# A change to a kernel

A Trainium2 kernel in Tile for eight cores. Each change is traced through the code before it is run; then its result is given, and at the end why.

## The inputs

From the reference program:

~~~python
kernel_name = 'mk_audio_tower_d2_tok_audfeat512_r4_1dc763'
~~~

The reference program's inputs, by name, type and shape, before any split over the cores:

~~~text
x: bfloat16 [64, 256, 64]
L0_tok_weight: bfloat16 [128, 192]
L0_tok_bias: bfloat16 [1, 128]
L0_attn_W_v: bfloat16 [128, 128]
L0_attn_W_theta: bfloat16 [128, 128]
L0_ffn_Wq: bfloat16 [1024, 128]
L0_ffn_bq: bfloat16 [1024]
L0_ffn_keys: bfloat16 [8, 2, 128, 64]
L0_ffn_w_down_embed: bfloat16 [16384, 128]
L0_ffn_w_up_embed: bfloat16 [16384, 128]
L1_attn_Wq: bfloat16 [128, 512]
L1_attn_Wk: bfloat16 [128, 512]
L1_attn_Wv: bfloat16 [128, 512]
L1_attn_Wo: bfloat16 [512, 128]
L1_attn_bo: bfloat16 [128]
L1_ffn_attn_w: bfloat16 [128, 1]
L1_ffn_attn_b: bfloat16 [1]
L1_ffn_gate_w: bfloat16 [128, 8]
L1_ffn_gate_b: bfloat16 [8]
L1_ffn_w1: bfloat16 [8, 128, 512]
L1_ffn_b1: bfloat16 [8, 512]
L1_ffn_w2: bfloat16 [8, 512, 128]
L1_ffn_b2: bfloat16 [8, 128]
~~~

## The kernel

This version passes the check below. Parts that the changes do not touch are left out, as marked.

~~~python
import numpy as np
import ml_dtypes
import concourse.bass as bass
import concourse.tile as tile
from concourse import mybir
BF = mybir.dt.bfloat16
F32 = mybir.dt.float32
I32 = mybir.dt.int32
U32 = mybir.dt.uint32
ALU = mybir.AluOpType
ACTF = mybir.ActivationFunctionType
AX = mybir.AxisListType
PSUM = bass.MemoryType.PSUM
DRAM = bass.MemoryType.DRAM
B, S, D = 8, 85, 128
N = B * S
HALF = 4 * S
CP, CH = 12, 8
DT = [(0, 106), (106, 106), (212, 106), (318, 108)]
GT = [(425, 128), (552, 128)]
DEND = 425
GXB = 108 * 128 * 2
GROUPS = [(5, 8), (0, 5)]
POSTS = [(5, 8), (2, 5), (0, 2)]
SETS = [(2, 8), (0, 2)]
GMAX = 5 * S
TX = 108
def input_shard_spec():
    return {"x": (("core_a", "core_b", "hbm"), None, None)}
class K:
    def __init__(self, tc, ins, outs):
        self.tc, self.nc, self.ins, self.outs = tc, tc.nc, ins, outs
    def const(self, arr, dt, name, back=False):
        nc = self.nc
        t = self.wt(list(arr.shape), dt, name) if back else self.wp.tile(list(arr.shape), dt, name=name)
        src = nc.inline_tensor(arr, name="c_" + name)
        eng = nc.sync if back else nc.scalar
        eng.dma_start(out=t[:], in_=src[tuple(slice(None) for _ in arr.shape)])
        return t
    def pin(self):
        self.nc.scalar.preload_act_table_set("natural_log_exp_and_others")
    def bankpair(self):
        return self.psX.tile([128, 2, 512], F32, name="px2")
    def bank(self, dt=F32):
        return self.psM.tile([128, 512 if dt == F32 else 1024], dt, name="pm")
    def sbank(self, dt=F32):
        return self.bank(dt) if self.side_m else self.bankc(dt)
    def scratch(self, dt=F32):
        return self.psY.tile([128, 512 if dt == F32 else 1024], dt, name="py")
    def bankc(self, dt=F32):
        return self.psC.tile([128, 512 if dt == F32 else 1024], dt, name="pc")
    def layernorm(self, h, out, lo, hi):
        nc = self.nc
        n = hi - lo
        hb = self.lp.tile([128, GMAX], BF, name="ln_hb")
# ... lines 56 to 60 left out
        xc = self.lp.tile([128, GMAX], F32, name="ln_xc")
        nc.vector.tensor_tensor(out=xc[:, 0:n], in0=h[:, lo:hi], in1=mp[:, 0:n], op=ALU.subtract)
        yield 1
        sq = self.lp.tile([128, GMAX], BF, name="ln_hb")
# ... lines 65 to 69 left out
        rs = self.lp.tile([128, GMAX], F32, name="ln_rs")
# ... lines 71 to 75 left out
    def run(self):
        tc, nc, ins = self.tc, self.nc, self.ins
        from contextlib import ExitStack
        with ExitStack() as es:
            P = lambda **k: es.enter_context(tc.tile_pool(**k))
            T = dict(reuse_waits="tile")
# ... lines 82 to 91 left out
            with ExitStack() as ds:
                D = lambda **k: ds.enter_context(tc.tile_pool(**k))
# ... lines 94 to 107 left out
            with tc.tile_pool(name="bw", bufs=1, **T) as self.bw, tc.tile_pool(name="bs", bufs=4, **T) as self.sp, tc.tile_pool(name="bs2", bufs=2, **T) as self.sq, ExitStack() as pst:
# ... lines 109 to 111 left out
    def bwt(self, shape, dt, name):
        return self.bw.tile(shape, dt, name=name)
    def wt(self, shape, dt, name):
        size = int(np.prod(shape[1:])) * (2 if dt == BF else 4)
        t = self.wa.tile(shape, dt, name=name, offset=self.wo)
        self.wo += (size + 31) // 32 * 32
        assert self.wo <= 32768
        return t
    def fa(self, shape, dt, name):
        size = int(np.prod(shape[1:])) * (2 if dt == BF else 4)
        t = self.ap.tile(shape, dt, name=name, offset=self.fo)
        self.fo += (size + 31) // 32 * 32
        assert self.fo <= GXB
        return t
    def at(self, shape, dt, name, off):
        return self.ap.tile(shape, dt, name=name, offset=off)
    def step(self):
        live = []
        for c in self.live:
            if next(c, None) is not None:
                live.append(c)
        self.live = live
        if self.gchunks and self.gpos <= self.clock and not self.live:
            self.start_chunk()
    def start_chunk(self):
        c = self.gather_chunk(*self.gchunks.pop(0))
        next(c)
        self.live.append(c)
        self.gpos += 7.8
    def flush(self, n):
        while self.gchunks and self.gchunks[0][0] < n:
            self.clock = max(self.clock, self.gpos)
            self.step()
        while self.live:
            self.step()
    def psum(self, stack, tag, x, m, c, y=0):
        for n, b in (("psX", x), ("psM", m), ("psC", c), ("psY", y)):
            if b:
                setattr(self, n, stack.enter_context(self.tc.tile_pool(name=n + tag, bufs=b, space=PSUM, reuse_waits="tile")))
    def setup(self):
# ... lines 152 to 165 left out
        self.onesd = wp.tile([128, 128], BF, name="onesd")
        nc.vector.memset(self.onesd[:], 1.0 / 128)
        self.ones = wp.tile([128, GMAX], BF, name="ones")
        nc.vector.memset(self.ones[:], 1.0)
        self.eps = wp.tile([128, 1], F32, name="eps")
# ... lines 171 to 177 left out
        self.codes = wp.tile([128, 128], I32, name="codes")
        nc.gpsimd.iota(self.codes[:], [[1, 128]], base=0, channel_multiplier=0)
        self.identf = self.const(np.eye(128).astype(np.float32), F32, "identf")
        self.wdn, self.wu = [], self.pw.tile([128, 128, 128], BF, name="wu")
# ... lines 182 to 189 left out
        self.awk = wp.tile([128, 512], BF, name="awk")
        self.xn1 = wp.tile([128, N], BF, name="xn1")
        self.ek0 = wp.tile([128, 4, 3 * S], BF, name="ek0")
        self.table = self.dp.tile([16384, 256], BF, name="table")
        self.iota = self.pw.tile([128, 128, CP], BF, name="iota")
        nc.gpsimd.iota(self.iota[:], [[1, 128], [0, CP]], base=0, channel_multiplier=0, allow_small_or_imprecise_dtypes=True)
    def load_back(self):
        nc, ins = self.nc, self.ins
        bf = ml_dtypes.bfloat16
        def row(name, n, src):
            t = self.wt([1, n], BF, name=name)
            nc.sync.dma_start(out=t[:], in_=src)
            return t
# ... lines 203 to 227 left out
        nc.sync.dma_start(out=self.w1[:], in_=ins["L1_ffn_w1"].rearrange("e d h -> d e h"))
        self.w2 = self.wt([128, 32, 128], BF, name="w2")
        nc.sync.dma_start(out=self.w2[:], in_=ins["L1_ffn_w2"].rearrange("e (c p) o -> p (e c) o", p=128))
        self.gbb = self.wt([128, 8], F32, "gbb")
        self.awb = self.wt([128, 128], BF, "awb")
        self.fabr = self.wt([1, 128], BF, "fabr")
        self.xn2 = self.wt([128, N], BF, "xn2")
        self.gates = self.wt([128, 8, 2], F32, "gates")
        self.pick = self.wt([128, 8, 2], U32, "pick")
    def back_weights(self):
        nc = self.nc
        pa = self.bank()
        nc.tensor.matmul(pa[:, 0:128], self.faw[:], self.ones[0:1, 0:128], start=True, stop=True)
        nc.vector.tensor_copy(out=self.awb[:], in_=pa[:, 0:128])
        nc.vector.tensor_copy(out=self.fabr[:], in_=self.fab[:].to_broadcast([1, 128]))
        nc.tensor.matmul(pa[:, 128:136], self.ones[0:1, 0:128], self.fgb[:], start=True, stop=True)
        nc.vector.tensor_copy(out=self.gbb[:], in_=pa[:, 128:136])
    def front_weights(self):
# ... lines 246 to 257 left out
        self.h = self.wp.tile([128, N], F32, name="h")
        self.q = self.wp.tile([128, N], BF, name="q")
# ... lines 260 to 262 left out
    def front(self, hf):
# ... lines 264 to 281 left out
        for _ in self.layernorm(h, xn, lo, hi):
# ... lines 283 to 297 left out
        for j in range(4):
# ... lines 299 to 301 left out
            nc.tensor.matmul(o, kv[:, j, :], xn[:, b * S:b * S + S], start=False, stop=True)
        nc.vector.tensor_tensor(out=h[:, lo:hi], in0=h[:, lo:hi], in1=po[:, 0:HALF], op=ALU.add)
        yield
        for _ in self.layernorm(h, q, lo, hi):
            yield
        yield
    def peer_weights(self):
# ... lines 309 to 318 left out
        M = self.pw.tile([128, 8, 2, 128], BF, name="M")
        bias = self.pw.tile([1, 8, 2, 128], BF, name="bias")
# ... lines 321 to 339 left out
    def build_tables(self):
        nc = self.nc
        tv = self.table[:, :].rearrange("(i j) (s d) -> i j s d", j=128, s=2)
        self.wdT = self.wa.tile([128, 128, 128], BF, name="wdT", offset=0)
        for c in range(8):
            js = slice(c * 16, c * 16 + 16)
            il = self.at([128, 16, 2, 128], BF, "il%d" % (c % 2), GXB + 32768 + 8192 * (c % 2))
            nc.gpsimd.tensor_copy(out=il[:, :, 0, :], in_=self.wdn[c][:])
            nc.gpsimd.tensor_copy(out=il[:, :, 1, :], in_=self.wu[:, js, :])
            nc.gpsimd.dma_start(out=tv[:, js, :, :], in_=il[:])
        nc.sync.dma_start(out=self.awk[:], in_=self.ins["L1_attn_Wk"][:, :])
    def wdt_unit(self, c):
        nc = self.nc
        pt = self.psX.tile([128, 2048], BF, name="px2")
        for j in range(16):
            nc.tensor.transpose(pt[:, j * 128:(j + 1) * 128], self.wdn[c][:, j, :], self.identb[:])
        dst, src = self.wdT[:, c * 16:c * 16 + 16, :], pt[:].rearrange("p (a b) -> p a b", b=128)
        if c % 2:
            nc.scalar.copy(dst, src)
        else:
            nc.vector.tensor_copy(out=dst, in_=src)
    def route(self, n0, T, ex):
        nc, sp = self.nc, self.sp
        Mf = self.M[:].rearrange("d h c e -> d (h c e)")
        bf = self.bias[:].rearrange("d h c e -> d (h c e)")
        v = sp.tile([128, 8, 2, 8], F32, name="v16")
        def scores(j):
            ps = self.scratch()
            nc.tensor.matmul(ps[0:T, :], self.q[:, n0:n0 + T], Mf[:, j * 512:(j + 1) * 512], start=True, stop=False)
            nc.tensor.matmul(ps[0:T, :], self.ones[0:1, 0:T], bf[:, j * 512:(j + 1) * 512], start=False, stop=True)
            return ps
        nxt = scores(0)
        for j in range(4):
            yield 1
            ps = nxt
            sc = sp.tile([128, 4, 128], I32, name="sc")
            nc.vector.scalar_tensor_tensor(out=sc[0:T], in0=ps[0:T, :].bitcast(I32).rearrange("p (a b) -> p a b", a=4), scalar=-128, in1=self.codes[0:T].unsqueeze(1).to_broadcast([T, 4, 128]), op0=ALU.bitwise_and, op1=ALU.bitwise_or)
            for g in range(4):
                nc.vector.max(out=v[0:T, j * 2 + g // 2, g % 2, :], in_=sc[0:T, g, :].bitcast(F32))
            if j < 3:
                nxt = scores(j + 1)
        yield 1
        c1 = sp.tile([128, 8, 8], I32, name="c1")
        c2 = sp.tile([128, 8, 8], I32, name="c2")
        nc.vector.tensor_scalar(out=c1[0:T], in0=v[0:T, :, 0, :].bitcast(I32), scalar1=127, scalar2=7, op0=ALU.bitwise_and, op1=ALU.logical_shift_left)
        nc.vector.tensor_scalar(out=c2[0:T], in0=v[0:T, :, 1, :].bitcast(I32), scalar1=127, scalar2=None, op0=ALU.bitwise_and)
        sm = sp.tile([128, 8, 20], F32, name="sm")
        cc = sp.tile([128, 8, 20], I32, name="cc")
        for (a0, na, nb, o) in ((0, 1, 8, 0), (1, 1, 4, 8), (2, 2, 2, 12), (4, 4, 1, 16)):
            shp = [T, 8, na, nb]
            def bc(ap_a, ap_b):
                return ap_a.unsqueeze(3).to_broadcast(shp), ap_b.unsqueeze(2).to_broadcast(shp)
            if na == 1:
                A = lambda t: t.to_broadcast([T, 8, nb])
                sa, sb = v[0:T, :, 0, a0:a0 + 1].to_broadcast([T, 8, nb]), v[0:T, :, 1, 0:nb]
                ca, cb = c1[0:T, :, a0:a0 + 1].to_broadcast([T, 8, nb]), c2[0:T, :, 0:nb]
                so, co = sm[0:T, :, o:o + nb], cc[0:T, :, o:o + nb]
            elif nb == 1:
                sa, sb = v[0:T, :, 0, a0:a0 + na], v[0:T, :, 1, 0:1].to_broadcast([T, 8, na])
                ca, cb = c1[0:T, :, a0:a0 + na], c2[0:T, :, 0:1].to_broadcast([T, 8, na])
                so, co = sm[0:T, :, o:o + na], cc[0:T, :, o:o + na]
            else:
                sa, sb = bc(v[0:T, :, 0, a0:a0 + na], v[0:T, :, 1, 0:nb])
                ca, cb = bc(c1[0:T, :, a0:a0 + na], c2[0:T, :, 0:nb])
                so = sm[0:T, :, o:o + 4].rearrange("p h (a b) -> p h a b", a=na)
                co = cc[0:T, :, o:o + 4].rearrange("p h (a b) -> p h a b", a=na)
            nc.vector.tensor_tensor(out=so, in0=sa, in1=sb, op=ALU.add)
            nc.vector.tensor_tensor(out=co, in0=ca, in1=cb, op=ALU.bitwise_or)
        nc.vector.scalar_tensor_tensor(out=sm[0:T].bitcast(I32), in0=sm[0:T].bitcast(I32), scalar=-16384, in1=cc[0:T], op0=ALU.bitwise_and, op1=ALU.bitwise_or)
        yield 1
        top = sp.tile([128, 8, 8], F32, name="top")
        for hh in range(8):
            nc.vector.max(out=top[0:T, hh, :], in_=sm[0:T, hh, :])
        code = self.ip.tile([128, 8, 8], I32, name="code%d" % n0)
        nc.vector.tensor_scalar(out=code[0:T], in0=top[0:T].bitcast(I32), scalar1=16383, scalar2=None, op0=ALU.bitwise_and)
        nc.vector.tensor_scalar(out=top[0:T].bitcast(I32), in0=top[0:T].bitcast(I32), scalar1=-16384, scalar2=8192, op0=ALU.bitwise_and, op1=ALU.bitwise_or)
        nc.vector.tensor_tensor(out=ex[0:T], in0=top[0:T], in1=top[0:T, :, 0:1].to_broadcast([T, 8, 8]), op=ALU.subtract)
        self.code = code
    def soft(self, name, n):
        nc = self.nc
        ex = self.ip.tile([128, n, 8, 8], F32, name="ex" + name)
        nc.gpsimd.memset(ex[:], 0.0)
        return ex
    def softmax(self, ex, n):
        nc = self.nc
        nc.scalar.activation(out=ex[:], in_=ex[:], func=ACTF.Exp)
        es = self.sp.tile([128, n, 8], F32, name="es%d" % n)
        nc.vector.tensor_reduce(out=es[:], in_=ex[:], axis=AX.X, op=ALU.add)
        nc.vector.reciprocal(out=es[:], in_=es[:])
        wt = self.sp.tile([128, n, 64], BF, name="wt%d" % n)
        nc.vector.tensor_tensor(out=wt[:].rearrange("p r (h k) -> p r h k", h=8), in0=ex[:], in1=es[:].unsqueeze(3).to_broadcast([128, n, 8, 8]), op=ALU.mult)
        return wt
    def gather_idx(self, n0, T, code):
        nc, sp = self.nc, self.sp
        P = T // 2
        cw = sp.tile([128, 64], F32, name="cw")
        nc.vector.tensor_copy(out=cw[0:T, :].rearrange("p (h k) -> p h k", h=8), in_=code[0:T])
        pt = self.scratch()
        nc.tensor.transpose(pt[0:64, 0:T], cw[0:T, :], self.identf[0:T, 0:T])
        idx = self.ip.tile([128, 64], U32, name="idx%d" % n0)
        pv = pt[0:64, 0:T].rearrange("p (a t) -> p a t", t=2)
        for t in range(2):
            nc.vector.tensor_copy(out=idx[t * 64:t * 64 + 64, 0:P], in_=pv[:, :, t])
        return idx
    def gather_wm(self, n0, T, wt, idx):
        nc, sp = self.nc, self.sp
        P = T // 2
        wm = self.ip.tile([128, 64, 2], BF, name="wm%d" % n0)
        nc.vector.memset(wm[:], 0.0)
        pt = self.scratch(BF)
        nc.tensor.transpose(pt[0:64, 0:T], wt[0:T, :], self.identb[0:T, 0:T])
        pv = pt[0:64, 0:T].rearrange("p (a t) -> p a t", t=2)
        for t in range(2):
            nc.vector.tensor_copy(out=wm[t * 64:t * 64 + 64, 0:P, t], in_=pv[:, :, t])
        skip = 1 if n0 == GT[1][0] else 0
        return [(n0 + 2 * c0, min(CH, P - c0), idx, wm, c0, skip if c0 == 0 else 0) for c0 in range(0, P, CH)]
    def gather_chunk(self, n0, n, idx, wm, c0, skip):
        nc = self.nc
        g = self.gp.tile([128, CH, 256], BF, name="g")
        for j in range(n):
            off = bass.IndirectOffsetOnAxis(ap=idx[:, c0 + j:c0 + j + 1], axis=0)
            if n0 == GT[0][0]:
                nc.gpsimd.indirect_dma_start(out=g[:, j, 0:128], out_offset=None, in_=self.ins["L0_ffn_w_down_embed"][:, :], in_offset=off)
                nc.gpsimd.indirect_dma_start(out=g[:, j, 128:256], out_offset=None, in_=self.ins["L0_ffn_w_up_embed"][:, :], in_offset=off)
            else:
                nc.gpsimd.indirect_dma_start(out=g[:, j, :], out_offset=None, in_=self.table[:, :], in_offset=off)
        pg = self.bank(BF)
        for j in range(n):
            nc.tensor.transpose(pg[:, j * 128:(j + 1) * 128], g[:, j, 0:128], self.identb[:])
        gt = self.gt2.tile([128, CH, 128], BF, name="gt")
# ... lines 470 to 473 left out
        for j in range(n):
            nc.tensor.matmul(px[:, 2 * j:2 * j + 2], gt[:, j, :], self.q[:, n0 + 2 * j:n0 + 2 * j + 2], start=True, stop=True)
        ge = self.gt2.tile([128, 2 * CH], BF, name="ge")
        if self.in_back:
            x = self.gt2.tile([128, 2 * CH], F32, name="gex")
            u = self.gt2.tile([128, 2 * CH], F32, name="geu")
            x, u = x[:, 0:2 * n], u[:, 0:2 * n]
            nc.vector.tensor_copy(out=x, in_=px)
            nc.vector.tensor_tensor(out=u, in0=x, in1=x, op=ALU.mult)
            nc.vector.tensor_scalar(out=u, in0=u, scalar1=0.044715, scalar2=1.0, op0=ALU.mult, op1=ALU.add)
            nc.vector.tensor_tensor(out=u, in0=u, in1=x, op=ALU.mult)
            nc.scalar.activation(out=u, in_=u, func=ACTF.Exp, scale=-2.0 * float(np.sqrt(2.0 / np.pi)))
            nc.vector.tensor_scalar(out=u, in0=u, scalar1=1.0, scalar2=None, op0=ALU.add)
            nc.vector.reciprocal(out=u, in_=u)
            nc.vector.tensor_tensor(out=ge[:, 0:2 * n], in0=u, in1=x, op=ALU.mult)
        else:
            nc.scalar.activation(out=ge[:, 0:2 * n], in_=px, func=ACTF.Gelu_apprx_tanh)
        yield 1
        V = self.gt2.tile([128, 2 * CH], BF, name="V")
        nc.vector.tensor_tensor(out=V[:, 0:2 * n], in0=ge[:, 0:2 * n], in1=wm[:, c0:c0 + n, :].rearrange("p a t -> p (a t)"), op=ALU.mult)
        yield 1
        for j in range(n):
            nc.tensor.matmul(po[:, 2 * j:2 * j + 2], g[:, j, 128:256], V[:, 2 * j:2 * j + 2], start=True, stop=True)
        hv = self.h[:, n0 + skip:n0 + 2 * n]
        nc.vector.tensor_tensor(out=hv, in0=hv, in1=po[:, skip:], op=ALU.add)
    def dense_ij(self, n0, T, code):
        nc, sp = self.nc, self.sp
        P = T // 2
        ij = sp.tile([128, 2, 64], I32, name="ij")
        cf = code[0:T].rearrange("p h k -> p (h k)")
        nc.vector.tensor_scalar(out=ij[0:T, 0, :], in0=cf, scalar1=7, scalar2=None, op0=ALU.logical_shift_right)
        nc.vector.tensor_scalar(out=ij[0:T, 1, :], in0=cf, scalar1=127, scalar2=None, op0=ALU.bitwise_and)
        cw = sp.tile([128, 2, 64], BF, name="cwb")
        nc.vector.tensor_copy(out=cw[0:T], in_=ij[0:T])
        pt = self.scratch(BF)
        nc.tensor.transpose(pt[:, 0:T], cw[0:T].rearrange("p a b -> p (a b)"), self.identb[0:T, 0:T])
        ijw = self.ip.tile([128, 3, 64], BF, name="ijw%d" % n0)
        for k in range(2):
            pv = pt[k * 64:k * 64 + 64, 0:T].rearrange("p (a t) -> p a t", t=2)
            for t in range(2):
                nc.vector.tensor_copy(out=ijw[t * 64:t * 64 + 64, k, 0:P], in_=pv[:, :, t])
        return ijw
    def dense_w(self, T, wt, ijw):
        nc = self.nc
        P = T // 2
        pt = self.scratch(BF)
        nc.tensor.transpose(pt[0:64, 0:T], wt[0:T, :], self.identb[0:T, 0:T])
        pv = pt[0:64, 0:T].rearrange("p (a t) -> p a t", t=2)
        for t in range(2):
            nc.vector.tensor_copy(out=ijw[t * 64:t * 64 + 64, 2, 0:P], in_=pv[:, :, t])
    def dense_x(self, n0, T, gx):
        nc = self.nc
        for j0 in range(0, 128, 4):
            ps = self.scratch()
            for j in range(4):
                nc.tensor.matmul(ps[:, j * T:(j + 1) * T], self.wdT[:, j0 + j, :], self.q[:, n0:n0 + T], start=True, stop=True)
            nc.scalar.activation(out=gx[:, 0:T, j0:j0 + 4].rearrange("p n j -> p j n"), in_=ps[:, 0:4 * T].rearrange("p (j n) -> p j n", n=T), func=ACTF.Gelu_apprx_tanh)
            yield 1
    def onehot(self, k, c0):
        nc = self.nc
        cn = min(CP, DT[k][1] // 2 - c0)
        u = self.nu % 2
        self.nu += 1
        A = self.at([128, 128, CP], BF, "ohA%d" % u, 2 * GXB + 3072 * u)
        Bm = self.at([128, 128, CP], BF, "ohB%d" % u, 2 * GXB + 6144 + 3072 * u)
        bc = lambda m: self.ijw[k][:, m, c0:c0 + cn].unsqueeze(1).to_broadcast([128, 128, cn])
        io = self.iota[:, :, 0:cn]
        self.AB = A, Bm
        nc.vector.tensor_tensor(out=A[:, :, 0:cn], in0=io, in1=bc(0), op=ALU.is_equal)
        yield
        nc.vector.tensor_tensor(out=A[:, :, 0:cn], in0=A[:, :, 0:cn], in1=bc(2), op=ALU.mult)
        yield
        nc.vector.tensor_tensor(out=Bm[:, :, 0:cn], in0=io, in1=bc(1), op=ALU.is_equal)
    def g_matmul(self, k, c0, g0, n, AB):
        A, Bm = AB
        pg = self.bankpair()
        for j in range(n):
            for t in range(2):
                pr = slice(t * 64, t * 64 + 64)
                self.nc.tensor.matmul(pg[:, t, j * 128:(j + 1) * 128], A[pr, :, g0 + j], Bm[pr, :, g0 + j], start=True, stop=True)
        return pg
    def g_evac(self, pg, n, direct):
        src = pg[:, :, 0:n * 128].rearrange("p t (j e) -> p j t e", e=128)
        if direct:
            return src
        self.ng = (self.ng + 1) % 3
        gs = self.at([128, 8, 128], BF, "gs%d" % self.ng, 2 * GXB + 12288 + 2048 * self.ng)
        self.nc.scalar.copy(gs[:, 0:2 * n, :].rearrange("p (j t) e -> p j t e", t=2), src)
        return gs[:, 0:2 * n, :]
    def g_apply(self, src, k, c0, g0, n, direct):
        r0 = 2 * (c0 + g0)
        gv = self.gx[k][:, r0:r0 + 2 * n, :]
        if direct:
            gv = gv.rearrange("p (j t) e -> p j t e", t=2)
        self.nc.vector.tensor_tensor(out=gv, in0=src, in1=gv, op=ALU.mult)
    def up(self, k):
        nc = self.nc
        n0, T = DT[k]
        po = self.bankc()
        for j in range(128):
            nc.tensor.matmul(po[:, 0:T], self.wu[:, j, :], self.gx[k][:, 0:T, j], start=(j == 0), stop=(j == 127))
            if j % 8 == 7:
                yield 1
        m = min(T, DEND - n0)
        nc.vector.tensor_tensor(out=self.h[:, n0:n0 + m], in0=self.h[:, n0:n0 + m], in1=po[:, 0:m], op=ALU.add)
    def late_routes(self):
        ex = self.soft("l", 3)
        yield from self.route(*GT[1], ex[:, 0])
        idx = self.gather_idx(*GT[1], self.code)
        yield 1
        for m in (2, 3):
            yield from self.route(*DT[m], ex[:, m - 1])
            self.ijw.append(self.dense_ij(*DT[m], self.code))
            yield 1
        wt = self.softmax(ex, 3)
        yield 1
        self.gchunks += self.gather_wm(*GT[1], wt[:, 0, :], idx)
        yield 1
        for m in (2, 3):
            self.dense_w(DT[m][1], wt[:, m - 1, :], self.ijw[m])
            yield 1
    def dense(self):
        nc, tc = self.nc, self.tc
        E = mybir.EngineType
        self.in_back = False
        self.gchunks, self.live = [], []
        self.clock = self.gpos = 0.0
        self.nu = self.ng = 0
        ex = self.soft("e", 3)
        ijw = self.ijw = []
        gx = self.gx = [None] * 4
        gx[0] = gx[2] = self.at([128, TX, 128], BF, "gx0", 0)
        xg = self.dense_x(*DT[0], gx[0])
        def xunits():
            for c in range(8):
                self.wdt_unit(c)
                yield
            for _ in xg:
                yield
        xu = xunits()
        with tc.manual_schedule(engines={E.PE}):
            for _ in self.route(*GT[0], ex[:, 2]):
                next(xu, None)
                next(xu, None)
            idx = self.gather_idx(*GT[0], self.code)
            for k in range(2):
                for _ in self.route(*DT[k], ex[:, k]):
                    for _ in range(3):
                        next(xu, None)
                ijw.append(self.dense_ij(*DT[k], self.code))
            wt = self.softmax(ex, 3)
            for k in range(2):
                self.dense_w(DT[k][1], wt[:, k, :], ijw[k])
            self.gchunks += self.gather_wm(*GT[0], wt[:, 2, :], idx)
            for _ in xu:
                pass
        gx[1] = gx[3] = self.at([128, TX, 128], BF, "gx1", GXB)
        late = self.late_routes()
        with tc.manual_schedule(engines={E.PE, E.Activation, E.DVE}):
            chunks = [(k, c0) for k, t in enumerate(DT) for c0 in range(0, t[1] // 2, CP)]
            for _ in self.onehot(*chunks[0]):
                pass
            AB = {chunks[0]: self.AB}
            groups = []
            for ci, (k, c0) in enumerate(chunks):
                cn = min(CP, DT[k][1] // 2 - c0)
                groups += [(ci, k, c0, g0, min(4, cn - g0)) for g0 in range(0, cn, 4)]
            per = [sum(1 for g in groups if g[1] == k) for k in range(len(DT))]
            oh, ohk, prev = None, None, None
            ups, x2, done, pos = [], self.dense_x(*DT[1], gx[1]), 0, 0
            m = 1
            pg = self.g_matmul(*groups[0][1:], AB[chunks[0]])
            for i, (ci, k, c0, g0, n) in enumerate(groups):
                if g0 == 0:
                    if oh is not None:
                        for _ in oh:
                            pass
                    oh = None
                    if ci + 1 < len(chunks):
                        oh, ohk = self.onehot(*chunks[ci + 1]), chunks[ci + 1]
                        next(oh)
                        AB[ohk] = self.AB
                src = self.g_evac(pg, n, False)
                if i + 1 < len(groups):
                    nx = groups[i + 1]
                    if nx[0] != ci and oh is not None:
                        for _ in oh:
                            pass
# ... lines 662 to 664 left out
                for _ in range(2 * m):
                    if x2 is not None:
                        next(x2, None)
                m = (16 * pos + per[k] - 1) // per[k] - done
                done += m
                if prev is not None:
                    self.g_apply(*prev)
                prev = (src, k, c0, g0, n, False)
                if oh is not None:
                    next(oh, None)
                for _ in range(m):
                    if ups and next(ups[0], None) is None:
                        ups.pop(0)
                if i + 1 == len(groups) or groups[i + 1][1] != k:
                    self.g_apply(*prev)
                    prev, done, pos, m = None, 0, 0, 0
                    for u in ups:
                        for _ in u:
                            pass
                    for _ in x2 or ():
                        pass
                    if k == len(DT) - 2:
                        self.load_back()
                    ups = [self.up(k)] if k + 1 < len(DT) else []
                    x2 = self.dense_x(*DT[k + 2], gx[k + 2]) if k + 2 < len(DT) else None
                if late is not None:
                    if next(late, None) is None:
                        late = None
                    self.clock += 1.0
                self.clock += 1.75
                self.step()
            self.flush(N)
            self.pin()
        self.in_back = True
    def back(self):
        (a0, a1), (b0, b1) = GROUPS
        eka, ekb = self.ek0, self.bw.tile([128, 4, GMAX], BF, name="ek1")
        ata, atb = [self.bw.tile([128, 4, GMAX], BF, name="at%d" % k) for k in range(2)]
        todo = [(b, a0, eka, ata) for b in range(a0, a1)]
        live, tick, stage = [], 0, 0
        up = self.up(len(DT) - 1)
        for _ in range(3):
            next(up)
        self.back_weights()
        for _ in self.attn_pre(a0, a1, eka):
            next(up, None)
        self.side_m = False
        def then():
            for _ in up:
                yield 1
            yield 1
            for i, _ in enumerate(self.attn_pre(b0, b1, ekb)):
                self.bready = i >= 7
                yield 1
        side = [then()]
        self.bready = self.tanh = False
        posts = [(p, ata if p[0] >= a0 else atb, a0 if p[0] >= a0 else b0) for p in POSTS]
        def sides():
            return [g for g in side if next(g, None) is not None]
        ndone = 0
        order = list(range(a0, a1)) + sorted(range(b0, b1), key=lambda b: (b < SETS[1][1], b))
        while True:
            if tick % 2 == 0 and todo:
                b, g0, ek, at = todo.pop(0)
                live.append([0, b, self.attn_seq(b * S, (b - g0) * S, ek, at)])
            for j, e in enumerate(sorted(live, key=lambda e: (1, 4, 6, 3, 5, 0, 2, 7).index(e[0]))):
                next(e[2])
                e[0] += 1
                if j == 1:
# ... lines 734 to 737 left out
            tick += 1
            if stage == 0 and self.bready:
                todo += [(b, b0, ekb, atb) for b in order[a1 - a0:]]
                stage = 1
            if stage == 1 and len(posts) > 1 and set(order[:ndone]) >= set(range(*posts[0][0])):
                side.append(self.attn_post(*posts.pop(0)))
            if stage == 1 and not todo and not live and len(posts) == 1:
                break
        self.side_m = True
        post = self.attn_post(*posts[0])
        self.tail(side, post)
    def tail(self, side, post):
        nc, sp = self.nc, self.sq
        flat = lambda t: t.rearrange("p a b -> p (a b)")
        regs = {}
        def load(b0, b1):
            _, r = nc.values_load_multi_w_load_instructions(
                self.pick[0:1, b0:b1, :].rearrange("a b k -> a (b k)"), engines=[mybir.EngineType.PE], min_val=0, max_val=7,
                skip_runtime_bounds_check_because="max_index over eight gate logits gives 0..7")
            for i, v in enumerate(r):
                regs[b0 + i // 2, i % 2] = v
        def first(b):
            ps = self.bankpair()
            xs = self.xn2[:, b * S:b * S + S]
            for k in range(2):
                r = regs[b, k]
                nc.tensor.matmul(ps[:, k, 0:4 * S], flat(self.bcat[0:4, bass.ds(r, 1), :]), self.blk[:], start=True, stop=False)
                for c in range(4):
                    nc.tensor.matmul(ps[:, k, c * S:c * S + S], flat(self.w1[:, bass.ds(r, 1), c * 128:c * 128 + 128]), xs, start=False, stop=(c == 3))
            return ps
        def hidden(ps):
            ht = sp.tile([128, 2, 4 * S], BF, name="ht")
            nc.scalar.activation(out=ht[:], in_=ps[:, :, 0:4 * S], func=ACTF.Gelu)
            return ht
        def second(b, ht):
            p2 = self.bank()
            for k in range(2):
                r = regs[b, k]
                o = p2[:, k * S:k * S + S]
                nc.tensor.matmul(o, flat(self.b2r[:, bass.ds(r, 1), :]), self.ones[0:1, 0:S], start=True, stop=False)
                for c in range(4):
                    w2 = self.w2[:].rearrange("p (e c) o -> p e c o", c=4)[:, :, c, :]
                    nc.tensor.matmul(o, flat(w2[:, bass.ds(r, 1), :]), ht[:, k, c * S:c * S + S], start=False, stop=(c == 3))
            eo = sp.tile([128, 2 * S], F32, name="eo")
            nc.scalar.activation(out=eo[:], in_=p2[:, 0:2 * S], func=ACTF.Gelu)
            hs = self.h[:, b * S:b * S + S]
            for k in range(2):
                nc.vector.scalar_tensor_tensor(out=hs, in0=eo[:, k * S:k * S + S], scalar=self.gates[:, b, k:k + 1], in1=hs, op0=ALU.mult, op1=ALU.add)
        seqs = [b for p in POSTS for b in range(*p)]
        starts = {p[0]: p for p in POSTS}
        load(*starts.pop(seqs[0]))
        ready = [first(seqs[0])]
        for i in range(10):
            next(post)
            side = [g for g in side if next(g, None) is not None]
            if i == 5:
                ready.append(first(seqs[1]))
        self.tanh = True
        side.append(post)
        def fill(n):
            for _ in range(n):
                side[:] = [g for g in side if next(g, None) is not None]
        hts = [hidden(ready[0])]
        for i, b in enumerate(seqs):
            if i + 1 < len(seqs):
                hts.append(hidden(ready[i + 1]))
            fill(2)
            second(b, hts[i])
            fill(2)
            if i + 2 < len(seqs):
                nb = seqs[i + 2]
                if nb in starts:
                    load(*starts.pop(nb))
                ready.append(first(nb))
            for lo, hi in SETS:
                if set(range(lo, hi)) <= set(seqs[:i + 1]) and b in range(lo, hi):
                    self.exchange(lo, hi)
    def attn_pre(self, b0, b1, ek):
        nc = self.nc
        lo, hi = b0 * S, b1 * S
        n = hi - lo
        yield from self.layernorm(self.h, self.xn1, lo, hi)
        yield 1
        for c in range(4):
            pk = self.sbank()
            nc.tensor.matmul(pk[:, 0:n], self.awk[:, c * 128:(c + 1) * 128], self.xn1[:, lo:hi], start=True, stop=True)
            nc.scalar.activation(out=ek[:, c, 0:n], in_=pk[:, 0:n], func=ACTF.Exp)
            yield 1
    def attn_post(self, p, at, off):
# ... lines 827 to 834 left out
        yield 1
        nc.vector.tensor_tensor(out=self.h[:, lo:hi], in0=po[:, 0:n], in1=self.h[:, lo:hi], op=ALU.add)
        yield from self.layernorm(self.h, self.xn2, lo, hi)
        yield 1
        yield from self.gate(b0, b1)
    def attn_seq(self, c0, l0, ek, at):
        nc, sp = self.nc, self.sp
# ... lines 842 to 846 left out
        va = sp.tile([S, 8, 65], BF, name="va")
# ... lines 848 to 850 left out
        qm = sp.tile([S, 8], F32, name="qm")
        yield 1
        nc.vector.tensor_reduce(out=qm[:], in_=pq, axis=AX.X, op=ALU.max)
        qs = sp.tile([S, 8, 64], F32, name="qs")
        nc.vector.tensor_tensor(out=qs[:], in0=pq, in1=qm[:].unsqueeze(2).to_broadcast([S, 8, 64]), op=ALU.subtract)
        qe = sp.tile([S, 8, 64], BF, name="qe")
        nc.scalar.activation(out=qe[:], in_=qs[:], func=ACTF.Exp)
        yield 1
        pt = self.bank(BF)
        for c in range(4):
            nc.tensor.transpose(pt[:, c * 86:c * 86 + S], qe[:, 2 * c:2 * c + 2, :].rearrange("p a b -> p (a b)"), self.identb[0:S, 0:S])
        qt = sp.tile([128, 4, S], BF, name="qt")
        nc.scalar.copy(qt[:], pt[:, 0:344].rearrange("p (c n) -> p c n", c=4)[:, :, 0:S])
        yield 1
        sT = sp.tile([S, 2, 4, S], BF, name="sT")
# ... lines 866 to 871 left out
        for a in range(2):
            nc.vector.tensor_tensor(out=sT[:, a], in0=pss[0:S, a, 0:4 * S].rearrange("m (c n) -> m c n", c=4), in1=self.mask[:].unsqueeze(1).to_broadcast([S, 4, S]), op=ALU.mult)
        yield 1
        pn = self.bankpair()
# ... lines 876 to 880 left out
        z = sp.tile([S, 2, 4], F32, name="qz")
        nc.vector.tensor_scalar(out=z[:], in0=pn[0:S, 0, 264:272].rearrange("p (g h) -> p g h", g=2), scalar1=8e-3, scalar2=None, op0=ALU.mult)
        nv = pn[0:S, :, 0:260].rearrange("p g (h e) -> p g h e", h=4)
        rr = sp.tile([S, 2, 4], F32, name="rr")
        nc.vector.tensor_tensor(out=rr[:], in0=nv[:, :, :, 64], in1=z[:], op=ALU.max)
        nc.vector.reciprocal(out=rr[:], in_=rr[:])
        ao = sp.tile([S, 8, 64], BF, name="ao")
        nc.vector.tensor_tensor(out=ao[:].rearrange("p (g h) e -> p g h e", g=2), in0=nv[:, :, :, 0:64], in1=rr[:].unsqueeze(3).to_broadcast([S, 2, 4, 64]), op=ALU.mult)
        yield 1
        pa = self.bank(BF)
# ... lines 891 to 894 left out
    def exp(self, out, in_, bias=None):
        nc = self.nc
        if not self.tanh:
            kw = {} if bias is None else dict(bias=bias)
            nc.scalar.activation(out=out, in_=in_, func=ACTF.Exp, **kw)
            return
        kw = {}
        if bias is not None:
            nc.vector.tensor_scalar(out=bias, in0=bias, scalar1=0.5, scalar2=None, op0=ALU.mult)
            kw = dict(bias=bias)
        nc.scalar.activation(out=out, in_=in_, func=ACTF.Tanh, scale=0.5, **kw)
        den = self.sq.tile([128, 128], F32, name="den")
        n = int(np.prod(out.shape[1:]))
        flat = out if len(out.shape) == 2 else out.rearrange("p a b -> p (a b)")
        d = den[0:out.shape[0], 0:n]
        nc.vector.tensor_scalar(out=d, in0=flat, scalar1=-1.0, scalar2=1.0, op0=ALU.mult, op1=ALU.add)
        nc.vector.reciprocal(out=d, in_=d)
        nc.vector.scalar_tensor_tensor(out=flat, in0=flat, scalar=1.0, in1=d, op0=ALU.add, op1=ALU.mult)
    def gate(self, b0, b1):
        nc, sp = self.nc, self.sq
        lo, hi = b0 * S, b1 * S
        n, nb = hi - lo, b1 - b0
        xn = self.xn2
        PB = 32 * nb
        ps = self.sbank()
        a = ps[0:PB, 0:S]
        gt = ps[0:S, 128:128 + 8 * nb].rearrange("p (b e) -> p b e", e=8)
        for b in range(nb):
            xb = xn[:, lo + b * S:lo + b * S + S]
            o = ps[32 * b:32 * b + 32, 0:S]
            nc.tensor.matmul(o, self.awb[:, 0:32], xb, start=True, stop=False, tile_position=(0, 32 * b))
            nc.tensor.matmul(o, self.fabr[:, 0:32], self.ones[0:1, 0:S], start=False, stop=True, tile_position=(0, 32 * b))
# ... lines 927 to 929 left out
        m = sp.tile([128, 1], F32, name="fm")
        nc.vector.tensor_reduce(out=m[0:PB], in_=a, axis=AX.X, op=ALU.max)
        nc.vector.tensor_scalar(out=m[0:PB], in0=m[0:PB], scalar1=-1.0, scalar2=None, op0=ALU.mult)
        ea = sp.tile([128, S], F32, name="fea")
        self.exp(ea[0:PB], a, m[0:PB])
        gs = sp.tile([S, 4, 9], F32, name="gsm")
# ... lines 936 to 941 left out
        aT = sp.tile([S, 4, 128], F32, name="faT")
        nc.vector.tensor_copy(out=aT[:, 0:nb], in_=pt[0:S, 0:PB].rearrange("p (b k) -> p b k", k=32)[:, :, 0:1].to_broadcast([S, nb, 128]))
        yield 1
        lgb = self.sbank()
# ... lines 946 to 949 left out
        z = sp.tile([128, 4], F32, name="fz")
        z = z[:, 0:nb]
        gl = sp.tile([128, 4, 8], F32, name="fgl")
        gl = gl[:, 0:nb]
        bc = lambda ap: ap.to_broadcast([128, nb, 8])
        nc.vector.reciprocal(out=z.unsqueeze(2), in_=lg[:, :, 8:9])
        nc.vector.tensor_tensor(out=gl, in0=lg[:, :, 0:8], in1=bc(z.unsqueeze(2)), op=ALU.mult)
        nc.vector.tensor_tensor(out=gl, in0=gl, in1=self.gbb[:].unsqueeze(1).to_broadcast([128, nb, 8]), op=ALU.add)
        t8 = sp.tile([128, 4, 8], F32, name="t8")
        for b in range(nb):
            nc.vector.max(out=t8[:, b, :], in_=gl[:, b, :])
        ge = sp.tile([128, 4, 8], F32, name="fge")
# ... lines 962 to 965 left out
        i8 = sp.tile([128, 4, 8], U32, name="i8")
# ... lines 967 to 970 left out
        z2 = sp.tile([128, 4], F32, name="fz2")
# ... lines 972 to 975 left out
        nc.vector.reciprocal(out=z, in_=z)
        nc.vector.tensor_tensor(out=self.gates[:, b0:b1, :], in0=ge[:, :, 0:2], in1=z.unsqueeze(2).to_broadcast([128, nb, 2]), op=ALU.mult)
        yield 1
    def exchange(self, b0, b1):
        nc, tc = self.nc, self.tc
        lo, hi = b0 * S, b1 * S
        n, f = hi - lo, b1 - b0
        hb = self.sq.tile([128, 6 * S], BF, name="hb")
        nc.vector.tensor_copy(out=hb[:, 0:n], in_=self.h[:, lo:hi])
        pt = self.bank(BF)
        hv = hb[:, 0:n].rearrange("d (p f) -> d f p", f=f)
        for j in range(f):
            nc.tensor.transpose(pt[0:S, j * 128:(j + 1) * 128], hv[:, j, :], self.identb[:])
        mine = self.bw.tile([128, f * 128], BF, name="mine%d" % b0)
        every = self.bwt([128, 8, f * 128], BF, "every%d" % b0)
        nc.gpsimd.memset(mine[64:128, :], 0.0)
        nc.scalar.copy(mine[0:S, :], pt[0:S, 0:f * 128])
        with tc.collective(replica_groups=[list(range(8))], shared_outs=[every[:]], sems=1) as cc:
            (recv,) = cc.sems
            cc.remote_dma_broadcast_einops(every[:], mine[:], remote_sem=recv, repeat="R p f -> S p R f")
            cc.wait_inc(recv, 16, acquire=[every[:]])
        ov = self.outs[0].rearrange("(r b) n d -> r (b n d)", r=8)[:, lo * 128:hi * 128].rearrange("r (p f) -> p r f", p=S)
        nc.sync.dma_start(out=ov, in_=every[0:S])
def kernel(tc, ins, outs):
    K(tc, ins, outs).run()
~~~

## The check

Each version is built for the chip and then run in the instruction-level simulator with its race detector on. The run must end, and the outputs must be finite and agree with the reference within bounds. A version can fail by a data race, a semaphore race, a deadlock, NaN or inf, wrong values, a read of memory that it has not written, or a refusal by the build. The simulator fills memory that was never written with NaN and refuses most reads of bytes that still belong to an earlier tile. Tile gives a tile its slot at its first write; tiles of one tag take their slots in the order in which the code first writes them, while other ready work may be reordered; a deadlock over slots is found when the kernel is built.

## Change 1, to the kernel above

~~~diff
--- before.py
+++ after.py
@@ -358,8 +358,9 @@
             nc.scalar.copy(dst, src)
         else:
             nc.vector.tensor_copy(out=dst, in_=src)
-    def route(self, n0, T, ex):
+    def route(self, n0, T):
         nc, sp = self.nc, self.sp
+        ex = sp.tile([128, 8, 8], F32, name="ex")
         Mf = self.M[:].rearrange("d h c e -> d (h c e)")
         bf = self.bias[:].rearrange("d h c e -> d (h c e)")
         v = sp.tile([128, 8, 2, 8], F32, name="v16")
@@ -414,20 +415,20 @@
         nc.vector.tensor_scalar(out=code[0:T], in0=top[0:T].bitcast(I32), scalar1=16383, scalar2=None, op0=ALU.bitwise_and)
         nc.vector.tensor_scalar(out=top[0:T].bitcast(I32), in0=top[0:T].bitcast(I32), scalar1=-16384, scalar2=8192, op0=ALU.bitwise_and, op1=ALU.bitwise_or)
         nc.vector.tensor_tensor(out=ex[0:T], in0=top[0:T], in1=top[0:T, :, 0:1].to_broadcast([T, 8, 8]), op=ALU.subtract)
-        self.code = code
-    def soft(self, name, n):
-        nc = self.nc
-        ex = self.ip.tile([128, n, 8, 8], F32, name="ex" + name)
-        nc.gpsimd.memset(ex[:], 0.0)
-        return ex
-    def softmax(self, ex, n):
-        nc = self.nc
-        nc.scalar.activation(out=ex[:], in_=ex[:], func=ACTF.Exp)
-        es = self.sp.tile([128, n, 8], F32, name="es%d" % n)
-        nc.vector.tensor_reduce(out=es[:], in_=ex[:], axis=AX.X, op=ALU.add)
-        nc.vector.reciprocal(out=es[:], in_=es[:])
-        wt = self.sp.tile([128, n, 64], BF, name="wt%d" % n)
-        nc.vector.tensor_tensor(out=wt[:].rearrange("p r (h k) -> p r h k", h=8), in0=ex[:], in1=es[:].unsqueeze(3).to_broadcast([128, n, 8, 8]), op=ALU.mult)
+        self.code, self.ex = code, ex
+    def softmax(self, ex, T):
+        nc, sp = self.nc, self.sp
+        ex = ex[0:T]
+        nc.scalar.activation(out=ex, in_=ex, func=ACTF.Tanh, scale=0.5)
+        den = sp.tile([128, 8, 8], F32, name="den")
+        nc.vector.tensor_scalar(out=den[0:T], in0=ex, scalar1=-1.0, scalar2=1.0, op0=ALU.mult, op1=ALU.add)
+        nc.vector.reciprocal(out=den[0:T], in_=den[0:T])
+        nc.vector.scalar_tensor_tensor(out=ex, in0=ex, scalar=1.0, in1=den[0:T], op0=ALU.add, op1=ALU.mult)
+        es = sp.tile([128, 8], F32, name="es")
+        nc.vector.tensor_reduce(out=es[0:T], in_=ex, axis=AX.X, op=ALU.add)
+        nc.vector.reciprocal(out=es[0:T], in_=es[0:T])
+        wt = sp.tile([128, 64], BF, name="wt")
+        nc.vector.tensor_tensor(out=wt[0:T].rearrange("p (h k) -> p h k", h=8), in0=ex, in1=es[0:T].unsqueeze(2).to_broadcast([T, 8, 8]), op=ALU.mult)
         return wt
     def gather_idx(self, n0, T, code):
         nc, sp = self.nc, self.sp
@@ -577,20 +578,20 @@
         m = min(T, DEND - n0)
         nc.vector.tensor_tensor(out=self.h[:, n0:n0 + m], in0=self.h[:, n0:n0 + m], in1=po[:, 0:m], op=ALU.add)
     def late_routes(self):
-        ex = self.soft("l", 3)
-        yield from self.route(*GT[1], ex[:, 0])
-        idx = self.gather_idx(*GT[1], self.code)
-        yield 1
-        for m in (2, 3):
-            yield from self.route(*DT[m], ex[:, m - 1])
-            self.ijw.append(self.dense_ij(*DT[m], self.code))
+        for kind, m in (("d", 1), ("g", 1), ("d", 2), ("d", 3)):
+            n0, T = (DT if kind == "d" else GT)[m]
+            yield from self.route(n0, T)
+            if kind == "d":
+                self.ijw.append(self.dense_ij(n0, T, self.code))
+            else:
+                idx = self.gather_idx(n0, T, self.code)
             yield 1
-        wt = self.softmax(ex, 3)
-        yield 1
-        self.gchunks += self.gather_wm(*GT[1], wt[:, 0, :], idx)
-        yield 1
-        for m in (2, 3):
-            self.dense_w(DT[m][1], wt[:, m - 1, :], self.ijw[m])
+            wt = self.softmax(self.ex, T)
+            yield 1
+            if kind == "d":
+                self.dense_w(T, wt, self.ijw[m])
+            else:
+                self.gchunks += self.gather_wm(n0, T, wt, idx)
             yield 1
     def dense(self):
         nc, tc = self.nc, self.tc
@@ -599,7 +600,6 @@
         self.gchunks, self.live = [], []
         self.clock = self.gpos = 0.0
         self.nu = self.ng = 0
-        ex = self.soft("e", 3)
         ijw = self.ijw = []
         gx = self.gx = [None] * 4
         gx[0] = gx[2] = self.at([128, TX, 128], BF, "gx0", 0)
@@ -612,19 +612,18 @@
                 yield
         xu = xunits()
         with tc.manual_schedule(engines={E.PE}):
-            for _ in self.route(*GT[0], ex[:, 2]):
-                next(xu, None)
-                next(xu, None)
+            for _ in self.route(*GT[0]):
+                for _ in range(3):
+                    next(xu, None)
             idx = self.gather_idx(*GT[0], self.code)
-            for k in range(2):
-                for _ in self.route(*DT[k], ex[:, k]):
-                    for _ in range(3):
-                        next(xu, None)
-                ijw.append(self.dense_ij(*DT[k], self.code))
-            wt = self.softmax(ex, 3)
-            for k in range(2):
-                self.dense_w(DT[k][1], wt[:, k, :], ijw[k])
-            self.gchunks += self.gather_wm(*GT[0], wt[:, 2, :], idx)
+            wt = self.softmax(self.ex, GT[0][1])
+            self.gchunks += self.gather_wm(*GT[0], wt, idx)
+            for _ in self.route(*DT[0]):
+                for _ in range(3):
+                    next(xu, None)
+            ijw.append(self.dense_ij(*DT[0], self.code))
+            wt = self.softmax(self.ex, DT[0][1])
+            self.dense_w(DT[0][1], wt, ijw[0])
             for _ in xu:
                 pass
         gx[1] = gx[3] = self.at([128, TX, 128], BF, "gx1", GXB)
@@ -688,9 +687,10 @@
                     ups = [self.up(k)] if k + 1 < len(DT) else []
                     x2 = self.dense_x(*DT[k + 2], gx[k + 2]) if k + 2 < len(DT) else None
                 if late is not None:
-                    if next(late, None) is None:
-                        late = None
-                    self.clock += 1.0
+                    for _ in range(2 if i % 4 == 0 else 1):
+                        if late is not None and next(late, None) is None:
+                            late = None
+                        self.clock += 1.0
                 self.clock += 1.75
                 self.step()
             self.flush(N)
@@ -764,7 +764,7 @@
                 nc.tensor.matmul(ps[:, k, 0:4 * S], flat(self.bcat[0:4, bass.ds(r, 1), :]), self.blk[:], start=True, stop=False)
                 for c in range(4):
                     nc.tensor.matmul(ps[:, k, c * S:c * S + S], flat(self.w1[:, bass.ds(r, 1), c * 128:c * 128 + 128]), xs, start=False, stop=(c == 3))
-            return ps
+                yield ps
         def hidden(ps):
             ht = sp.tile([128, 2, 4 * S], BF, name="ht")
             nc.scalar.activation(out=ht[:], in_=ps[:, :, 0:4 * S], func=ACTF.Gelu)
@@ -786,12 +786,16 @@
         seqs = [b for p in POSTS for b in range(*p)]
         starts = {p[0]: p for p in POSTS}
         load(*starts.pop(seqs[0]))
-        ready = [first(seqs[0])]
+        halves, ready = [], []
+        for b in seqs[0:2]:
+            halves += [first(b)] * 2
         for i in range(10):
             next(post)
             side = [g for g in side if next(g, None) is not None]
-            if i == 5:
-                ready.append(first(seqs[1]))
+            if i in (0, 2, 5, 9):
+                ps = next(halves.pop(0))
+                if i in (2, 9):
+                    ready.append(ps)
         self.tanh = True
         side.append(post)
         def fill(n):
@@ -808,7 +812,7 @@
                 nb = seqs[i + 2]
                 if nb in starts:
                     load(*starts.pop(nb))
-                ready.append(first(nb))
+                ready.append(list(first(nb))[1])
             for lo, hi in SETS:
                 if set(range(lo, hi)) <= set(seqs[:i + 1]) and b in range(lo, hi):
                     self.exchange(lo, hi)
~~~

### Trace

1. The hunks, in order.
   - `route` drops its `ex` argument and allocates `ex` [128,8,8] F32 from `sp`.
   - `soft` goes. `softmax(ex, T)` now uses Tanh and new `sp` tags `den`, `es`, `wt` on rows 0:T, and `self.ex` is new.
   - `late_routes` runs d1, g1, d2, d3, each with its own softmax.
   - `dense` loses `soft("e", 3)`. The first phase now routes GT[0] and DT[0] only, with three `xu` steps per yield.
   - The group loop advances `late` twice when `i % 4 == 0`.
   - `first` becomes a generator, one half per `k`. The tail draws halves at i = 0, 2, 5, 9, and later calls use `list(first(nb))[1]`.

2. Softmax arithmetic. For x = top minus its first entry, x ≤ 0. `scale=0.5` gives t = tanh(x/2), in [-1, 0]. `den` = 1 − t lies in [1, 2], so the reciprocal is safe. `(t + 1) * 1/den` equals e^x. At x = 0 it is 1, so `es` is at least about 1 and its reciprocal is finite. For very negative x, t is near −1 and the result near 0, with an absolute error around 1e-7, far below the bf16 rounding of the larger entries of `wt`. The Trainium skill's ScalarE page gives tanh a tighter generation budget than exp (4 against 400 ULP). No NaN source and no wrong value arises here.

3. Could rows at T and above be read unwritten, now that the memset of `ex` is gone? For T = 106, `ex[0:T]` is written by the subtract. Tanh, `den[0:T]`, `es[0:T]` and `wt[0:T]` stay in rows 0:106. The readers are `wt[0:T, :]` with `identb[0:T, 0:T]` in `dense_w` and `gather_wm`. No read reaches row 106, so this closes.

4. Shapes. `ex` is [T,8,8], and the reduce over X gives [T,8]. `es[0:T].unsqueeze(2)` is broadcast to [T,8,8], and `wt[0:T]` is viewed as (h k) with h = 8, so k = 8. Both tensor inputs start at partition 0 in SBUF, so they share a quadrant. In-place elementwise use has identical input and output patterns, hence no shifted overlap.

5. Does `self.ex` still name the right tile when softmax reads it? `route` sets it last. In `late_routes` one yield separates `dense_ij` from `softmax`, and nothing else in the loop calls `route`. In the first phase softmax follows at once. `self.code` is consumed before the next route as well.

6. Is `ijw[1]` there before `onehot` of k = 1? DT[0] has 53 pairs, in chunks of 12, 12, 12, 12, 5, that is 3+3+3+3+2 = 14 groups. The one-hot of chunk (1,0) starts at i = 12, when `self.ijw[1]` is indexed and `bc(2)` follows. One `late` round has six yields in `route` plus three, nine advances, with `dense_w` done within the ninth. Advances after i = 0..6 total 2, 3, 4, 5, 7, 8, 9. `ijw[1]` is therefore complete after i = 6, well before i = 12.

7. Middle and last trips. The g1 round ends at advance 18, d2 at 27, d3 at 36. The k = 2 one-hot starts at i = 26; by the end of i = 25 there were 26 + 7 = 33 advances, so d2 is done. The k = 3 one-hot starts at i = 40; by the end of i = 39 there were 40 + 10 = 50, past 36. The append order 0, 1, 2, 3 makes `self.ijw[m]` index correctly, with the g round appending nothing. `late` ends inside the 56 groups, and the inner `late is not None` guard handles exhaustion in the first of two steps.

8. Gather chunks. GT[0]'s eight chunks enter before the group loop, GT[1]'s at advance 18. `gchunks` keeps GT[0] before GT[1]. The extra `clock` only changes when chunks start, and `flush(N)` drains the rest, since the last chunk's start is 664 < 680. The `idx` and `wm` tiles are named by `n0`, so the two sets are distinct. All chunks still occur, each once.

9. Could the slots lock? In the group loop PE, ACT and DVE follow code order. The new chain tanh (ACT), four-plus DVE operations, transpose (PE) has each producer earlier in the code than its consumer. In the first phase PE is fixed: the GT[0] `gather_wm` transpose now precedes `scores(0)` of DT[0]. It waits on route and softmax work of GT[0], and for its `scratch` slot on the readers of earlier `scratch` tiles, all of whose PE parts were issued earlier. No score tile is outstanding there, because the fourth is read before route ends. `ex`, `den`, `es`, `wt` rotate with readers ahead of the next writer. `sp`'s buffer count in this phase is left out, but no tile is held across a later allocation of its tag.

10. Space. Per buffer the new tags hold 256 + 256 + 32 + 128 = 672 bytes against 96 + 384 = 480 before, and two 768-byte `ex` tiles leave `ip`. The growth is small or negative; the total is not formable from printed lines.

11. The first phase's `xu` holds 8 + 32 = 40 units. Six yields times three, twice, advance 36, and `for _ in xu` drains the rest, so `gx[0]` is complete before the group loop's code.

12. Tail. `halves` is [g5, g5, g6, g6], since `[first(b)] * 2` repeats one generator. i = 0 runs k = 0 of batch 5; i = 2 runs k = 1 and appends its tile; i = 5 and i = 9 do the same for batch 6. `ready` has two entries before `hidden(ready[0])` and `hidden(ready[1])`. `regs[5,*]` and `regs[6,*]` come from `load(5, 8)`, executed before the lazy bodies.

13. Does splitting the halves let another matmul disturb accumulation? `ps[:, k, ...]` gives each k its own 2 KiB bank (512 F32). Each half begins with `start=True` over columns 0:340 and finishes its four accumulations before yielding. The PSUM page says such a clear covers only the bank containing the output, so k = 1 cannot clear k = 0. Intervening `post` matmuls write other live tiles.

14. The batch-6 pair is first written at i = 5, and two pairs were already held from there before; batch 5's moves only one `post` step later. `psX`'s count and `attn_post`'s body are partly left out, but the number held does not rise. `list(first(nb))[1]` issues both halves and returns the same tile, as the old return did.

15. Weighing. No fault was met. The riskiest new access is `bc(2)` of `ijw[1]` in the one-hot at i = 12, closed by `range(2 if i % 4 == 0 else 1)`, which completes `dense_w` by i = 6. The forecast is a pass; the residual doubt lies in the unseen pool counts.

Verdict before the run: it passes the check (chance of passing: 88 in 100).

### Result

The version passed the check.

## Why change 1 passed

A near version read memory that it had not written, or went out of bounds:

~~~text
concourse.bass_interp.WorkerFailure: Worker process crashed during simulation: 1 (exit code 1), 2 (exit code 1), 3 (exit code 1), 4 (exit code 1), 5 (exit code 1), 6 (exit code 1), 7 (exit code 1), 8 (exit code 1)
Worker 1 raised RuntimeError: Attempt to read data for sbuf tensor ijw212_2511 (id: 242) accessed memory that's uninitialized
(The other workers' errors are in this exception's `raised`, and on stderr.)
~~~

From that version to this one:

~~~diff
--- before.py
+++ after.py
@@ -688,7 +688,8 @@
                     x2 = self.dense_x(*DT[k + 2], gx[k + 2]) if k + 2 < len(DT) else None
                 if late is not None:
-                    if next(late, None) is None:
-                        late = None
-                    self.clock += 1.0
+                    for _ in range(2 if i % 4 == 0 else 1):
+                        if late is not None and next(late, None) is None:
+                            late = None
+                        self.clock += 1.0
                 self.clock += 1.75
                 self.step()
~~~

It could break most easily where a one-hot reads its weights. `bc(2)` reads plane 2 of `self.ijw[k]`, which `dense_w` fills in the ninth advance of each "d" round of `late_routes` (six yields in `route`, three after).

The rounds run d1, g1, d2, d3, so plane 2 of `ijw[2]` is written in advance 27. With 14 groups per block, the one-hot of chunk (2, 0) is created at i = 26. In that same trip `next(oh, None)` reaches the `bc(2)` multiply, ahead of `next(late, None)`.

The near version made one advance per trip, so only 26 stood before that read; the 27th came later in trip 26. Its message names `ijw212`, which is `DT[2][0]`, and "uninitialized". No instruction is named, but planes 0 and 1 are written in advance 25 and every later multiply of that block comes after advance 27, so by the count the read is this multiply.

`for _ in range(2 if i % 4 == 0 else 1)` makes 27 advances by the end of i = 20. The other two blocks hold at either pace: d1 needs 9 before i = 12, d3 needs 36 before i = 40. The rule is Tile's: the write must be issued before the read, since Tile can order a read only after a write already traced. The message agrees, in that it reports a read of uninitialized bytes of that tile.

On a chip. No chip run of this version is shown, and a pass in the simulator leaves that open.

The trace in hindsight. The forecast was right. Step 7 decided it: 33 advances by the end of i = 25 against the 27 needed; recounted, both stand. Step 6 also recounts correctly.

Step 15 misplaces the risk: it says the access of `ijw[1]` is "closed by `range(2 if i % 4 == 0 else 1)`". One advance per trip would finish that `dense_w` at i = 8, still before i = 12, so the line is not needed there. The access it protects is `ijw[2]` at i = 26.

Steps 9, 10 and 14 rested on pool counts and bodies that are left out; the pass settles in the checker the slot, space and `psX` doubts they left.

To carry over. When work that a software-pipelined loop consumes is moved into a generator advanced per trip, count the advances each block's last write needs against the trip and position within the trip of its first read, for every block.
